# A change to a kernel

A Trainium2 kernel in raw Bass. Each change is traced through the code before it is run; then its result is given, and at the end why.

## The inputs

From the reference program:

~~~python
kernel_name = 'mk_decoder_preln_d4_seqx_r8_0bc415'
~~~

The reference program's inputs, by name, type and shape:

~~~text
x: float32 [8, 56, 128]
ctx_1024: float32 [8, 1500, 128]
mask_BxS2_ik0: int32 [8, 1500]
L0_attn_in_proj_w: float32 [384, 128]
L0_attn_in_proj_b: float32 [384]
L0_attn_out_w: float32 [128, 128]
L0_attn_out_b: float32 [128]
L0_attn_lin1_w: float32 [512, 128]
L0_attn_lin1_b: float32 [512]
L0_attn_lin2_w: float32 [128, 512]
L0_attn_lin2_b: float32 [128]
L0_attn_ln1_g: float32 [128]
L0_attn_ln1_b: float32 [128]
L0_attn_ln2_g: float32 [128]
L0_attn_ln2_b: float32 [128]
L0_xattn_Wq: float32 [128, 128]
L0_xattn_Wkv: float32 [256, 128]
L0_xattn_Wout: float32 [128, 128]
L0_ffn_ln_g: float32 [128]
L0_ffn_ln_b: float32 [128]
L0_ffn_Wq: float32 [128, 1024]
L0_ffn_Wk: float32 [128, 1024]
L0_ffn_Wv: float32 [128, 1024]
L0_ffn_q_scale: float32 [16, 1, 64]
L0_ffn_k_scale: float32 [16, 1, 64]
L0_ffn_Wo: float32 [1024, 128]
L0_ffn_gate_w: float32 [128, 8]
L0_ffn_gate_b: float32 [8]
L0_ffn_w1: float32 [8, 128, 512]
L0_ffn_b1: float32 [8, 512]
L0_ffn_w2: float32 [8, 512, 128]
L0_ffn_b2: float32 [8, 128]
L1_attn_norm1_w: float32 [128]
L1_attn_Wq: float32 [128, 128]
L1_attn_Wk: float32 [128, 128]
L1_attn_Wv: float32 [128, 128]
L1_attn_beta_w: float32 [128, 1]
L1_attn_beta_b: float32 [1]
L1_attn_Wo: float32 [128, 128]
L1_attn_alpha_logit: float32 [128]
L1_attn_norm2_w: float32 [128]
L1_attn_w_gate: float32 [128, 256]
L1_attn_w_up: float32 [128, 256]
L1_attn_w_down: float32 [256, 128]
L1_ffn_Wg: float32 [128, 8]
L1_ffn_W1: float32 [8, 128, 512]
L1_ffn_b1: float32 [8, 512]
L1_ffn_W2: float32 [8, 512, 128]
L1_ffn_b2: float32 [8, 128]
L2_attn_w_norm: float32 [128]
L2_attn_W_in: float32 [512, 128]
L2_attn_W_dt: float32 [256, 256]
L2_attn_b_dt: float32 [256]
L2_attn_W_out: float32 [128, 256]
L2_xattn_q_w: float32 [128, 128]
L2_xattn_q_b: float32 [128]
L2_xattn_k_w: float32 [128, 128]
L2_xattn_k_b: float32 [128]
L2_xattn_v_w: float32 [128, 128]
L2_xattn_v_b: float32 [128]
L2_ffn_weight: float32 [128, 128]
L3_attn_time_decay: float32 [64]
L3_attn_time_first: float32 [64]
L3_attn_W_key: float32 [64, 128]
L3_attn_W_value: float32 [64, 128]
L3_attn_W_output: float32 [128, 64]
L3_attn_W_shift: float32 [128, 128]
L3_attn_shift_gate: float32 [128]
L3_attn_ln_w: float32 [128]
L3_attn_ln_b: float32 [128]
L3_xattn_Wq: float32 [128, 128]
L3_xattn_bq: float32 [128]
L3_xattn_Wk: float32 [128, 128]
L3_xattn_bk: float32 [128]
L3_xattn_Wv: float32 [128, 128]
L3_xattn_bv: float32 [128]
L3_xattn_Wo: float32 [128, 128]
L3_xattn_bo: float32 [128]
L3_ffn_router: float32 [128, 8]
L3_ffn_experts_gate: float32 [8, 128, 64]
L3_ffn_experts_up: float32 [8, 128, 64]
L3_ffn_experts_down: float32 [8, 64, 128]
L3_ffn_shared_gate: float32 [128, 128]
L3_ffn_shared_up: float32 [128, 128]
L3_ffn_shared_down: float32 [128, 128]
~~~

## The kernel

This version passes the check below. Parts that the changes do not touch are left out, as marked.

~~~python
import concourse.bass as bass
from concourse import mybir
from contextlib import ExitStack
import math
import numpy as np
B, S, D = 8, 56, 128
T = B * S
SK = 1500
KP, KJ = 125, 12
E, F = 8, 512
# ... lines 11 to 16 stand in the diff
    ("ident", 128), ("mean", 128), ("ones", 128), ("half", 128),
    ("fold", S), ("blk8", 16), ("blk16", 32), ("headmask", 16), ("causal", S),
    ("iota", 8), ("reset", T), ("inlow", TT), ("inup", TT), ("offlow", TT), ("upper", TT),
    ("hadamard", 128),
    ("l0a_q", 128), ("l0a_k", 128), ("l0a_v", 128), ("l0a_out", 128), ("l0a_w1", F), ("l0a_w2", F),
    ("l0x_q", 128), ("l0x_qr", 128), ("l0x_k", 128), ("l0x_kr", 128), ("l0x_v", 128), ("l0x_out", 128),
    ("l0f_gate", 8), ("l0f_b1", E * FC),
# ... lines 24 to 52 left out
NBIG = sum(n for _, n in BIG0)
XL = [
    dict(name="l0x", hd=16, G=4, R=32, K1=128, K2=128, halves=1, rope=True, scale=0.25, valid=0),
    dict(name="l2x", hd=8, G=8, R=16, K1=65, K2=97, halves=2, rope=False, scale=1 / math.sqrt(8), valid=1),
    dict(name="l3x", hd=8, G=8, R=16, K1=65, K2=97, halves=2, rope=False, scale=8 ** -0.5, valid=2),
]
MASKROW, SHIFTROW = 64, 96
def slots(cfg):
    two = cfg["halves"] == 2
    out = []
    for s in range(KJ):
        scores = [2 * s, 2 * s + 1] if two else [s]
        if two:
            maxima = [3 * (s - 1) + k for k in range(3)] if 1 <= s <= 8 else []
        else:
            maxima = [2 * (s - 3) + k for k in range(2)] if 3 <= s <= 8 else []
        other = []
        if s < 3:
            other = [("V", s)] + ([("F", 0)] if s == 0 else [])
        elif cfg["rope"] and s < 6:
            other = [("T", s - 3)]
        elif cfg["rope"] and s < 9:
            other = [("K", s - 6), ("R", s - 6)]
        elif cfg["rope"] and s == 9:
            other = [("G", 0)]
        elif s < 6:
            other = [("K", s - 3)]
        if s == 9:
            other = other + [("DG", 0)]
# ... lines 82 to 87 stand in the diff
    def at(self, L, b, k=0):
        return b * self.per[L] + (B * sum(self.per[:L]) + k)
UNITS = Count(KJ, 2 * KJ, 2 * KJ)
MAXES = Count(12, 24, 24)
ONE, THREE, SHIFTS = Count(1, 1, 1), Count(3, 3, 3), Count(1, 2, 2)
LAG = 3
KUSES = Count(6, 3, 3)
# ... lines 95 to 97 left out
NORM_AT = {name: n + 1 for n, (name, _) in enumerate(NORMS)}
MEAN_AT = {name: sum(c for _, c in NORMS[:n + 1]) for n, (name, _) in enumerate(NORMS)}
def build(nc, small, big0, big1, ctx, mrow, mcol, rope, out, scratch):
    f32, f16, bf16 = mybir.dt.float32, mybir.dt.float16, mybir.dt.bfloat16
    i32, u32 = mybir.dt.int32, mybir.dt.uint32
    ALU, ACT, AX = mybir.AluOpType, mybir.ActivationFunctionType, mybir.AxisListType
    kscr, qscr, mscr, cscr = scratch
    es = ExitStack()
    with es:
# ... lines 107 to 109 left out
        def sem(name):
            if name not in made:
                made[name] = es.enter_context(nc.semaphore(name))
            return made[name]
        W = sb("W", [128, NSMALL])
        WB = sb("WB", [128, NBIG])
        def w(name, a=0, n=None, p=128, p0=0):
            o, m = LATE_AT[name] if name in LATE_AT else AT[name]
            return (WB if name in LATE_AT else W)[p0:p, o + a:o + a + (m - a if n is None else n)]
# ... lines 119 to 124 left out
        X = w("x")
        IDN = w("ident")
        Y = sb("Y", [128, T])
        Z = sb("Z", [128, T])
        XC = sb("XC", [128, T])
        SQ = sb("SQ", [128, T])
        RS = sb("RS", [128, T])
        KS = sb("KS", [128, 2, 12000 + 288], f16)
        KS32 = KS[:, :, :].rearrange("p a n -> p (a n)").bitcast(f32)
        R = sb("R", [128, 2 * KJ * D + 2 * SK + SK])
        CT = R[0:KP, 0:2 * KJ * D].rearrange("p (a j d) -> p a j d", a=2, j=KJ)
        KHL = R[:, 2 * KJ * D:2 * KJ * D + 2 * SK].bitcast(f16).rearrange(
            "p (a h n) -> p a h n", a=2, h=2)
        CTT = R[:, 2 * KJ * D + 2 * SK:]
        VA = sb("VA", [KP, 2, KJ * 264], f16)
        QS = sb("QS", [128, 2, 1024], f16)
        QH = sb("QH", [128, 2, T], f16)
        PH = sb("PH", [KP, 4, 8, SP2], f16)
        PL = sb("PL", [KP, 4, 8, SP2], f16)
        PR = (XC, SQ)
        MX = sb("MX", [128, 2, 24])
        MM = sb("MM", [128, 2, 8])
        DG = sb("DG", [128, 1024], f16)
        RD = sb("RD", [128, 2, 8])
        OM = sb("OM", [128, 2, 2, 128])
        VC = sb("VC", [KP, 2, KJ])
        VALID = sb("VALID", [KP, 3, B, KJ])
        AO = sb("AO", [128, 1 + B, S])
        GC = sb("GC", [128, B, 128])
        SEL96 = sb("SEL96", [128, 128], f16)
        ONE16 = sb("ONE16", [128, KP], f16)
        IDH = sb("IDH", [128, 128], f16)
        PS = es.enter_context(nc.psum_tensor("PS", [128, 8, 512], f32))
# ... lines 158 to 160 left out
        def link(eng, name, ins):
            chains[name] = chains.get(name, 0) + 1
            ins.then_inc(sem(name), 1)
            eng.wait_ge(sem(name), chains[name])
        def one(i):
            return bass.ds(i, 1)
# ... lines 167 to 169 left out
        V, A, G, PE = nc.vector, nc.scalar, nc.gpsimd, nc.tensor
        def mm(out_, l, r, start=True, stop=True, skip=False):
            return PE.matmul(out_, l, r, start=start, stop=stop, skip_group_check=skip)
        CLEAR = 1
        def norm_pe(pe, name, src, ready):
            if dict(NORMS)[name]:
                pe.wait_ge(*ready)
                mm(bank(0), w("mean"), src).then_inc(sem("mean_ready"), 1)
            pe.wait_ge(sem("square_ready"), NORM_AT[name])
            mm(bank(1), w("mean"), SQ[:, :]).then_inc(sem("var_ready"), 1)
        def norm_act(act, name, src, eps, ready=None):
            if dict(NORMS)[name]:
                act.wait_ge(sem("centred"), MEAN_AT[name])
                src = XC[:, :]
            else:
                act.wait_ge(*ready)
            A.activation(SQ[:, :], src, ACT.Square).then_inc(sem("square_ready"), 1)
            act.wait_ge(sem("var_ready"), NORM_AT[name])
            link(act, "act_chain", A.activation(RS[:, :], bank(1), ACT.Ln, bias=eps))
            A.activation(RS[:, :], RS[:, :], ACT.Exp, scale=-0.5).then_inc(sem("rstd_ready"), 1)
        def norm_dve(dve, name, src, dst, gain=None, shift=None):
            if dict(NORMS)[name]:
                dve.wait_ge(sem("mean_ready"), MEAN_AT[name])
                V.tensor_tensor(XC[:, :], src, bank(0), ALU.subtract).then_inc(sem("centred"), 1)
                src = XC[:, :]
            dve.wait_ge(sem("rstd_ready"), NORM_AT[name])
            if gain is None:
                V.tensor_tensor(dst, src, RS[:, :], ALU.mult).then_inc(sem("norm_ready"), 1)
            elif shift is None:
                V.scalar_tensor_tensor(dst, src, gain, RS[:, :], ALU.mult, ALU.mult).then_inc(sem("norm_ready"), 1)
# ... lines 200 to 202 left out
        def normed(eng, name):
            eng.wait_ge(sem("norm_ready"), NORM_AT[name])
        def x_is(n):
            return sem("x_ready"), n + 1
# ... lines 207 to 214 left out
        def l0a_pe(pe):
# ... lines 216 to 224 left out
            def scores(b):
# ... lines 226 to 256 left out
        def l0a_act(act):
            norm_act(act, "l0a", X, 1e-5)
            act.wait_ge(sem("l0a_proj"), 2)
            A.activation(k0, bank(3), ACT.Identity, bias=w("l0a_bk")).then_inc(sem("l0a_kv"), 1)
            act.wait_ge(sem("l0a_proj"), 3)
            A.activation(v0.rearrange("p (a n) -> p a n", a=2), PS[0:S, 4:6, :], ACT.Copy).then_inc(sem("l0a_kv"), 1)
            for b in range(B):
                act.wait_ge(sem("l0a_less"), b + 1)
                A.activation(SM[0:S, b % 2, :], SM[0:S, b % 2, :], ACT.Exp).then_inc(sem("l0a_exp"), 1)
            act.wait_ge(sem("l0a_pv"), B)
            for n in range(2):
                A.activation(OG[:, n * 512:(n + 1) * 512], PS[0:S, 2 + n, :], ACT.Gelu).then_inc(sem("l0a_gelu"), 1)
            norm_act(act, "l0a_1", None, 1e-5)
            for f in range(FC):
                act.wait_ge(sem("l0a_up"), f + 1)
                A.activation(H4[:, f, :], bank((2, 3, 6, 7)[f]), ACT.Gelu, bias=w("l0a_b1", f, 1)).then_inc(sem("l0a_h"), 1)
# ... lines 273 to 281 left out
        def l0a_dve(dve):
# ... lines 283 to 285 left out
            def less(b):
# ... lines 287 to 291 left out
                V.tensor_tensor(SM[0:S, b % 2, :].rearrange("p (a h t) -> p a h t", a=2, h=8), ps,
                                bc(M16.rearrange("p (a h) -> p a h", a=2).unsqueeze(3), S, 2, 8, S),
                                ALU.subtract).then_inc(sem("l0a_less"), 1)
            less(0)
            for b in range(B):
# ... lines 297 to 301 left out
                link(dve, "dve_chain", V.tensor_reduce(
                    D16, SM[0:S, b % 2, :].rearrange("p (h t) -> p h t", h=16), AX.X, ALU.add))
# ... lines 304 to 318 left out
        ROPE_K = KS[:, 0, 6144:6144 + 6000].bitcast(f32)
        ROPE_Q = sb("ROPE_Q", [128, 2, S])
        SR = sb("SR", [128, 2, 512], f16)
        KT = KS[:, 1, 6144:6144 + 6000].bitcast(f32).rearrange("p (c r n) -> p c r n", c=3, r=2)
# ... lines 323 to 327 left out
        def folds(L, n):
            return L * (B + 1) + n
        CTX = R[:, 0:2 * SK].rearrange("p (a k) -> p a k", a=2)
        def features(L, u):
            return CTX[:, u, :] if L else CTT
        K_HALF = [(4, 5, 5), (0, 5, 5)]
        Q_DMAS, C_DMAS = (8, 8, 8), (1, 1, 1)
        def va(cfg, u):
            return VA[:, u, 0:KJ * cfg["G"] * (4 * cfg["hd"] + 1)].rearrange(
                "p (j g n) -> p j g n", j=KJ, g=cfg["G"])
        def ks(cfg, u, k=128):
            return KS[0:k, u, 0:cfg["G"] * SK].rearrange("p (g n) -> p g n", g=cfg["G"])
        def qs(cfg, u):
            return QS[:, u, 0:cfg["G"] * 128].rearrange("p (g h t) -> p g h t", g=cfg["G"], h=2)
        def steps(eng, L, step):
            step(-1, 0, -2, False, False, True)
            step(-1, 1, -1, False, True, True)
            with eng.Fori(0, 3) as i:
                for u in range(2):
# ... lines 347 to 352 stand in the diff
            sp.wait_ge(sem("q_split"), L + 1)
            sp.dma_start(qscr, QH[:, :, :]).then_inc(sem("q_out"), 16)
            sp.wait_ge(sem("q_out"), 16 * (L + 1))
            def stack_k(i, u, b, half):
                gs = cfg["G"] // cfg["halves"]
                g0 = half * gs
                done = sem(f"k_in{u}{half}")
                for n in range(4):
                    sp.dma_start(ks(cfg, u)[cfg["R"] * n:cfg["R"] * (n + 1), g0:g0 + gs, :],
                                 kscr[u, :, n % 2, :].rearrange("(g p) n -> p g n", p=cfg["R"])[:, g0:g0 + gs, :]
                                 ).then_inc(done, 16)
                if cfg["valid"]:
                    sp.dma_start(ks(cfg, u)[MASKROW:MASKROW + 1, g0:g0 + gs, :],
                                 bc(mscr[cfg["valid"] - 1, one(b), :].unsqueeze(1), 1, gs, SK)).then_inc(done, 16)
            def step(i, u, b, has_d, has_c, has_b):
                if has_b:
                    ic, uc = later(i, u, 2)
                    if L == 0:
                        if has_d:
                            sp.wait_ge(sem("t_ready"), THREE.at(L, b + 1))
                            sp.wait_ge(sem("g_ready"), ONE.at(L, b + 1))
                        sp.dma_start(CT[:, uc, :, :], ctx[one(b + 2)].rearrange("o (p j) d -> (o p) j d", j=KJ)
                                     ).then_inc(sem(f"ctx_in{uc}"), 16)
                    else:
                        if has_d:
                            sp.wait_ge(sem("v_ready"), THREE.at(L, b + 1))
                        sp.dma_start(CTX[:, uc, :], cscr[one(b + 2)].rearrange("o d k -> (o d) k")
                                     ).then_inc(sem(f"ctx_in{uc}"), 16)
                if has_c:
                    ic, uc = later(i, u, 1)
                    if has_d:
                        sp.wait_ge(sem("s_ready"), UNITS.at(L, b, CLEAR))
# ... lines 385 to 389 left out
                    for h in range(2):
                        for n in range(4):
                            r0 = cfg["R"] * n + cfg["hd"] * h
                            src = qscr[:, n // 2, bass.ds((b + 1) * S, S)].rearrange(
                                "(g h p) t -> h p g t", h=2, p=cfg["hd"])[h]
                            sp.dma_start(qs(cfg, uc)[r0:r0 + cfg["hd"], :, h, 0:S], src
                                         ).then_inc(sem(f"q_in{uc}"), 16)
                if has_b:
                    ic, uc = later(i, u, 2)
                    if L == 0:
                        sp.wait_ge(sem("t_copied"), THREE.at(L, b + 3))
                        sp.dma_start(cscr[one(b + 2)].rearrange("o d k -> (o d) k"), CTT).then_inc(sem("ctt_out"), 16)
                    if cfg["rope"]:
                        sp.wait_ge(sem("k_split"), THREE.at(L, b + 3))
                    else:
                        sp.wait_ge(sem("k_free"), KUSES.at(L, b + 3))
                    if has_d:
                        for half in range(cfg["halves"]):
                            sp.wait_ge(sem(f"k_in{u}{half}"), dma_at(L, i, K_HALF[half]))
                    sp.dma_start(kscr[uc], KHL[:, uc, :, :]).then_inc(sem(f"k_out{uc}"), 16)
                    if cfg["halves"] == 2:
                        sp.wait_ge(sem(f"k_out{uc}"), dma_at(L, ic, C_DMAS))
                        if has_d:
                            sp.wait_ge(sem("s_ready"), UNITS.at(L, b, KJ + CLEAR))
                        stack_k(ic, uc, b + 2, 0)
            for b in range(-2, B - 1):
                step(b // 2, b % 2, b, b >= 0, b >= -1, b < B - 2)
            if L == 0:
# ... lines 418 to 424 stand in the diff
            mm(bank(2), w(nm + "_q"), Y[:, :]).then_inc(sem("q_proj"), 1)
            if cfg["rope"]:
                mm(bank(3), w(nm + "_qr"), Y[:, :]).then_inc(sem("q_proj"), 1)
            pe.wait_ge(sem("q_split"), L + 1)
            if L == 0:
                pe.wait_ge(sem("sel_ready"), 1)
# ... lines 431 to 482 stand in the diff
                    for k in range(4):
                        g = half * 4 + k
                        dst = PS[0:KP, 3 + m % 3, k * 112:(k + 1) * 112].rearrange("p (h t) -> p h t", h=2)
                        last = mm(dst, ks(cfg, u, cfg["K2"])[:, g, j * KP:(j + 1) * KP],
                                  qs(cfg, u)[0:cfg["K2"], g, :, 0:S], True, not cfg["rope"])
                        if cfg["rope"]:
# ... lines 489 to 491 left out
                def pv_unit(m):
                    half, j = divmod(m, KJ)
                    pe.wait_ge(sem("l_ready"), UNITS.at(L, b, m + 1 + 2))
                    for k in range(4):
                        g = half * 4 + k
                        mm(PS[:, 6, g * wide:(g + 1) * wide], PH[:, m % 4, 2 * k:2 * k + 2, :],
                           va(cfg, u)[:, j, g, :], j == 0 and g == 0, False, True)
                        last = mm(PS[:, 6, g * wide:g * wide + 2 * hd + 1], PL[:, m % 4, 2 * k:2 * k + 2, :],
                                  va(cfg, u)[:, j, g, 0:2 * hd + 1], False, j == KJ - 1, True)
                    last.then_inc(sem("p_ready"), 1)
                def max_unit(c):
                    g, third = divmod(c, 3)
                    if c == 0:
                        pe.wait_ge(sem(f"q_in{u1}"), dma_at(L, i1, Q_DMAS))
# ... lines 506 to 513 stand in the diff
                    pe.wait_ge(sem("sh_copied"), SHIFTS.at(L, b + 1))
                units = 12 * cfg["halves"]
                for scores, maxima, other in slots(cfg):
                    if has_d:
                        for m in scores:
                            score_unit(m)
                            if m >= LAG:
                                pv_unit(m - LAG)
                    if has_c:
                        for c in maxima:
# ... lines 524 to 542 stand in the diff
                i1, u1 = later(i, u, 1)
                i2, u2 = later(i, u, 2)
                for scores, maxima, other in slots(cfg):
                    if has_d:
                        for m in scores:
                            act.wait_ge(sem("s_ready"), UNITS.at(L, b, m + 1 + CLEAR))
                            act.wait_ge(sem("p_ready"), UNITS.at(L, b, m - 3 + 4))
                            A.activation(PH[:, m % 4, :, 0:S],
                                         PS[0:KP, 3 + m % 3, 0:T].rearrange("p (h t) -> p h t", h=8), ACT.Exp)
                            act.wait_ge(sem("l_ready"), UNITS.at(L, b, m - 1 + 2))
                            A.activation(PR[m % 2][0:KP, :], PS[0:KP, 3 + m % 3, 0:T], ACT.Exp
                                         ).then_inc(sem("e_ready"), 1)
                    for kind, c in other:
                        if kind == "T" and has_b:
                            act.wait_ge(sem("t_ready"), THREE.at(L, b + 2, c + 1))
# ... lines 558 to 582 stand in the diff
                def by_token(k):
                    return bc(ROPE_Q[:, k, :].unsqueeze(1), 128, B, S)
                dve.wait_ge(sem("rope_in"), 48)
                dve.wait_ge(sem("q_proj"), 1)
                link(dve, "dve_chain", V.tensor_tensor(Z[:, :].rearrange("p (b t) -> p b t", b=B),
                     bank(2).rearrange("p (b t) -> p b t", b=B), by_token(0), ALU.mult))
                dve.wait_ge(sem("q_proj"), 2)
# ... lines 590 to 592 left out
                link(dve, "dve_chain", V.tensor_scalar(Z[:, :], Z[:, :], cfg["scale"], None, ALU.mult))
            else:
                dve.wait_ge(sem("q_proj"), L + 2)
                link(dve, "dve_chain", V.tensor_scalar(Z[:, :], bank(2), w(nm + "_bq"), cfg["scale"], ALU.add, ALU.mult))
            link(dve, "dve_chain", V.tensor_copy(QH[:, 0, :], Z[:, :]))
            V.tensor_tensor(QH[:, 1, :], Z[:, :], QH[:, 0, :], ALU.subtract).then_inc(sem("q_split"), 1)
            def step(i, u, b, has_d, has_c, has_b):
# ... lines 600 to 614 stand in the diff
                            dst = va(cfg, u1)
                            if c == 0:
                                V.tensor_copy(VC[:, u1:u1 + 1, :], VALID[:, cfg["valid"], one(b + 1), :]
                                              ).then_inc(sem("valid_here"), 1)
# ... lines 619 to 625 stand in the diff
                            dve.wait_ge(sem("v_high"), THREE.at(L, b + 1, c + 1))
                            V.tensor_tensor(dst[:, 4 * c:4 * c + 4, :, 2 * hd + 1:wide], v, high, ALU.subtract
# ... lines 628 to 636 stand in the diff
                                    dve.wait_ge(sem("k_split"), THREE.at(L, b + 1, c + 1))
                                dve.wait_ge(sem("k_ready"), KUSES.at(L, b + 2, 2 * c + r + 1))
                                V.tensor_tensor(KT[:, c, r, :], src, ROPE_K[:, r * SK + c * 500:r * SK + (c + 1) * 500],
                                                ALU.mult).then_inc(sem("k_free"), 1)
                            else:
                                dve.wait_ge(sem("kh_ready"), THREE.at(L - 1, b + 2, c + 1))
                                V.scalar_tensor_tensor(KHL[:, u2, 1, c * 500:(c + 1) * 500], src, w(nm + "_bk"),
                                                       KHL[:, u2, 0, c * 500:(c + 1) * 500], ALU.add, ALU.subtract
                                                       ).then_inc(sem("k_free"), 1)
                        if kind == "DG" and has_c:
                            dve.wait_ge(sem("m_done"), MAXES.at(L, b + 2, 3))
                            V.tensor_reduce(MM[:, u1, 0:G_], MX[:, u1, 0:3 * G_].rearrange("p (g c) -> p g c", c=3),
                                            AX.X, ALU.max, negate=True).then_inc(sem("mm_done"), 1)
                            dve.wait_ge(sem("mm_done"), ONE.at(L, b + 2))
                            V.tensor_tensor(DG[:, 0:G_ * 128].rearrange("p (g n) -> p g n", g=G_),
                                            bc(IDH[:, :].unsqueeze(1), 128, G_, 128),
                                            bc(MM[:, u1, 0:G_].unsqueeze(2), 128, G_, 128), ALU.mult
                                            ).then_inc(sem("dg_ready"), 1)
                if has_d:
                    pv = PS[:, 6, 0:G_ * wide].rearrange("p (g n) -> p g n", g=G_)
                    om = OM[:, u, :, :].rearrange("p a (g n) -> p a g n", g=G_)
                    dve.wait_ge(sem("p_ready"), UNITS.at(L, b + 1, 4))
                    V.reciprocal(RD[:, u, 0:G_], pv[:, :, 2 * hd])
                    V.tensor_copy(om[:, 0], pv[:, :, 0:2 * hd]).then_inc(sem("om_half"), 1)
                    dve.wait_ge(sem("om_half"), OM_STEPS.at(L, b, 1))
                    V.tensor_tensor(om[:, 1], bc(w("blk8" if hd == 8 else "blk16").unsqueeze(1), 128, G_, 2 * hd),
                                    bc(RD[:, u, 0:G_].unsqueeze(2), 128, G_, 2 * hd), ALU.mult)
                    V.tensor_tensor(om[:, 0], om[:, 0], pv[:, :, 2 * hd + 1:wide], ALU.add).then_inc(sem("om_half"), 1)
                    dve.wait_ge(sem("om_half"), OM_STEPS.at(L, b, 2))
# ... lines 666 to 690 stand in the diff
                                pool.wait_ge(sem(f"k_out{u2}"), dma_at(L, i, C_DMAS))
                            G.tensor_tensor(hi, KT[:, c, 0, :], KT[:, c, 1, :], ALU.add).then_inc(sem("k_high"), 1)
                            pool.wait_ge(sem("k_high"), THREE.at(L, b + 2, c + 1))
                            G.tensor_tensor(KT[:, c, 0, :], KT[:, c, 0, :], KT[:, c, 1, :], ALU.add
                                            ).then_inc(sem("k_whole"), 1)
                            pool.wait_ge(sem("k_whole"), THREE.at(L, b + 2, c + 1))
                            G.tensor_tensor(lo, KT[:, c, 0, :], hi, ALU.subtract).then_inc(sem("k_split"), 1)
            steps(pool, L, step)
        def l0x_end_pe(pe):
            pe.wait_ge(sem("f_copied"), folds(0, B + 1))
            mm(bank(2), w("l0x_out"), AO[:, 1:, :]).then_inc(sem("l0x_o"), 1)
# ... lines 702 to 705 left out
        GB = KS32[:, 0:E * T].rearrange("p (e t) -> p e t", e=E)
        HR = KS32[:, 4096:4096 + 3 * T].rearrange("p (a t) -> p a t", a=3)
# ... lines 708 to 712 left out
        def moe_pe(pe, nm, hin):
            pe.wait_ge(sem("router_cf"), ROUTER_AT[nm])
            for e in range(E):
                if e >= 2:
                    pe.wait_ge(sem("moe_gb"), MOE_AT[nm] * E + e - 1)
                mm(bank(2 + e % 2), bc(w("ident", e, 1, 8), 8, 128), CF[:, :]).then_inc(sem("moe_bc"), 1)
            def down(m):
                pe.wait_ge(sem("moe_hg"), MOE_AT[nm] * E * FC + m + 1)
                mm(bank(6), wb("w2", m * 128, 128), HR[:, m % 3, :], m == 0, False).then_inc(sem("moe_dn"), 1)
            pe.wait_ge(sem("moe_gb"), MOE_AT[nm] * E + E)
            for m in range(E * FC):
                if m >= 4:
                    pe.wait_ge(sem("moe_hid"), MOE_AT[nm] * E * FC + m - 3)
# ... lines 726 to 730 left out
            mm(bank(6), w(nm + "_b2", 0, 128, 8), CF[:, :], False, True).then_inc(sem("moe_sum"), 1)
        def moe_act(act, nm, func):
            for m in range(E * FC):
                act.wait_ge(sem("moe_up"), MOE_AT[nm] * E * FC + m + 1)
                if m >= 3:
                    act.wait_ge(sem("moe_dn"), MOE_AT[nm] * E * FC + m - 2)
                A.activation(HR[:, m % 3, :], bank(2 + m % 4), func, bias=w(nm + "_b1", m, 1)
                             ).then_inc(sem("moe_hid"), 1)
        def moe_dve(dve, nm):
            for e in range(E):
                dve.wait_ge(sem("moe_bc"), MOE_AT[nm] * E + e + 1)
                V.tensor_copy(GB[:, e, :], bank(2 + e % 2)).then_inc(sem("moe_gb"), 1)
            dve.wait_ge(sem("moe_gb"), MOE_AT[nm] * E + E)
            for m in range(E * FC):
                dve.wait_ge(sem("moe_hid"), MOE_AT[nm] * E * FC + m + 1)
                V.tensor_tensor(HR[:, m % 3, :], HR[:, m % 3, :], GB[:, m // FC, :], ALU.mult
                                ).then_inc(sem("moe_hg"), 1)
        def router_pe(pe, nm, hin, weights, bias=None):
# ... lines 749 to 754 left out
        def to_experts_pe(pe, nm, mats):
            pe.wait_ge(sem("router_route"), ROUTER_AT[nm])
# ... lines 757 to 762 left out
        def softmax_dve(dve, nm, top=False):
            dve.wait_ge(sem("router_logits"), ROUTER_AT[nm])
            link(dve, "dve_chain", V.tensor_copy(TK[:, 0], PS[0:TT, 7, 0:32].rearrange("p (j e) -> p j e", j=NT)))
            link(dve, "dve_chain", V.tensor_reduce(TS[:, 0, :], TK[:, 0], AX.X, ALU.max))
            V.tensor_tensor(TK[:, 1], TK[:, 0], col(0), ALU.subtract).then_inc(sem("router_gless"), 1)
# ... lines 768 to 776 left out
            dve.wait_ge(sem("router_gexp"), ROUTER_AT[nm])
            link(dve, "dve_chain", V.tensor_reduce(TS[:, 1, :], TK[:, 1], AX.X, ALU.add))
            link(dve, "dve_chain", V.reciprocal(TS[:, 1, :], TS[:, 1, :]))
        def softmax_act(act, nm):
            act.wait_ge(sem("router_gless"), ROUTER_AT[nm])
            A.activation(TK[:, 1], TK[:, 1], ACT.Exp).then_inc(sem("router_gexp"), 1)
# ... lines 783 to 789 left out
        def l0f_pe(pe):
# ... lines 791 to 810 left out
            def scores(b):
# ... lines 812 to 854 left out
        def l0f_act(act):
            norm_act(act, "l0f", X, 1e-5)
            norm_act(act, "l0f_1", None, 1e-5)
            def inverse(m):
# ... lines 859 to 862 left out
                A.activation(RR[:, m % 2, :], RR[:, m % 2, :], ACT.Exp, scale=-0.5).then_inc(sem("l0f_rs"), 1)
            for m in range(16):
# ... lines 865 to 867 left out
                A.activation(RQ[:, m % 2, :], bank(2 + m % 2), ACT.Square).then_inc(sem("l0f_sq"), 1)
# ... lines 869 to 871 left out
            for b in range(B):
# ... lines 873 to 878 left out
                A.activation(SB2[:, b % 2, :], SB2[:, b % 2, :], ACT.Exp).then_inc(sem("l0f_e"), 1)
# ... lines 880 to 886 left out
        def l0f_pool(pool):
            pool.wait_ge(*x_is(2))
            G.memset(QK[:, 0:8, :, S:SP2], 0.0).then_inc(sem("l0f_clear"), 1)
        def l0f_dve(dve):
# ... lines 891 to 899 left out
            def less(b):
# ... lines 901 to 908 left out
                V.tensor_tensor(s, s, bc(m8.unsqueeze(2), 128, 8, S), ALU.subtract).then_inc(sem("l0f_sb"), 1)
# ... lines 910 to 990 left out
        def l1a_act(act):
# ... lines 992 to 994 left out
            A.activation(SQ[:, :], bank(2), ACT.Square).then_inc(sem("l1a_ksq"), 1)
            act.wait_ge(sem("l1a_proj"), 2)
            A.activation(AL[:, 0:1], w("l1a_alpha"), ACT.Sigmoid).then_inc(sem("l1a_gates"), 1)
            A.activation(lbt, bank(3), ACT.Sigmoid, bias=w("l1a_bb")).then_inc(sem("l1a_gates"), 1)
            act.wait_ge(sem("l1a_kss"), 1)
            A.activation(lnr, bank(6), ACT.Sqrt).then_inc(sem("l1a_norm"), 1)
            norm_act(act, "l1a_2", Z[:, :], 1e-6, (sem("l1a_sb"), 13))
            for n in range(2):
                act.wait_ge(sem("l1a_mlp"), 2 * n + 2)
                A.activation(piece(n), bank(2 + n), ACT.Silu).then_inc(sem("l1a_silu"), 1)
        def l1a_dve(dve):
# ... lines 1006 to 1023 left out
            def done(k):
# ... lines 1025 to 1080 left out
        def l1x_act(act):
            norm_act(act, "l1x", X, 1e-5)
            act.wait_ge(sem("l1x_less"), 1)
            A.activation(LX, LX, ACT.Exp, scale=1 / math.sqrt(D)).then_inc(sem("l1x_e"), 1)
        def l1x_dve(dve):
# ... lines 1086 to 1089 left out
            V.tensor_tensor(LX.rearrange("p (a b n) -> p a b n", a=2, b=4), LXP,
                            bc(m8.rearrange("p (a b) -> p a b", a=2).unsqueeze(3), S, 2, 4, 128),
                            ALU.subtract).then_inc(sem("l1x_less"), 1)
# ... lines 1093 to 1154 left out
        def l2a_act(act):
            norm_act(act, "l2a", X, 1e-5)
            norm_act(act, "l2a_1", Y[:, :], 1e-5, (sem("norm_ready"), NORM_AT["l2a"]))
            for n in range(4):
                act.wait_ge(sem("l2a_uz"), n + 1)
                A.activation(r(n), bank(2 + n), ACT.Silu).then_inc(sem("l2a_silu"), 1)
            for n in range(2):
                act.wait_ge(sem("l2a_dt"), n + 1)
                A.activation(r(4 + n), bank(6 + n), ACT.Sigmoid, bias=w("l2a_bdt", n, 1)).then_inc(sem("l2a_lam"), 1)
# ... lines 1164 to 1176 left out
        def l2x_end_dve(dve):
            dve.wait_ge(sem("f_copied"), folds(1, B + 1))
# ... lines 1179 to 1183 left out
        def l2f_pe(pe):
# ... lines 1185 to 1190 left out
            PE.transpose(PS[:, 3, 0:128], R[:, 512:640], IDN).then_inc(sem("l2f_t"), 1)
# ... lines 1192 to 1239 left out
        def l3a_act(act):
            A.activation(GD[:, 0:1], w("l3a_gate"), ACT.Sigmoid).then_inc(sem("l3a_vecs"), 1)
            A.activation(GD[0:ST, 2:3], w("l3a_first", p=ST), ACT.Exp).then_inc(sem("l3a_vecs"), 1)
            A.activation(GD[0:ST, 3:4], w("l3a_decay", p=ST), ACT.Exp).then_inc(sem("l3a_vecs"), 1)
# ... lines 1244 to 1246 left out
            A.activation(R[0:ST, 0:T], bank(3, T, ST), ACT.Sigmoid).then_inc(sem("l3a_sig"), 1)
            act.wait_ge(sem("l3a_sig"), 1)
            act.wait_ge(sem("l3a_neg"), 1)
            A.activation(R[0:ST, 0:T], R[0:ST, 0:T], ACT.Exp, scale=VEC[0:ST, 0:1]).then_inc(sem("l3a_sig"), 1)
# ... lines 1251 to 1273 left out
        def l3x_end_dve(dve):
            dve.wait_ge(sem("f_copied"), folds(2, B + 1))
# ... lines 1276 to 1305 left out
        def l3f_act(act):
            norm_act(act, "l3f", X, 1e-5)
            softmax_act(act, "l3f")
            for n in range(5):
# ... lines 1310 to 1312 left out
                A.activation(r(2 * (n % 2)), bank(2 if n % 2 else 5), ACT.Silu).then_inc(sem("l3f_silu"), 1)
# ... lines 1314 to 1335 left out
        KT32 = VA[:, 0, 0:2 * B * KJ].bitcast(i32)
        R16 = R[0:8, SK:2 * SK].bitcast(f16).rearrange("p (v k) -> p v k", v=2)
        @block.sync
        def _(sp):
# ... lines 1340 to 1342 left out
            sp.dma_start(R[0:8, 0:SK].bitcast(i32), mrow).then_inc(sem("mask_in"), 16)
            sp.dma_start(KT32, mcol).then_inc(sem("mask_in"), 16)
            for n in range(2):
                sp.dma_start(ROPE_K[:, n * SK:(n + 1) * SK], rope[:, n * SK:(n + 1) * SK]).then_inc(sem("rope_in"), 16)
            sp.dma_start(ROPE_Q[:, :, :], rope[:, 2 * SK:2 * SK + 2 * S].rearrange("p (a t) -> p a t", a=2)
# ... lines 1348 to 1357 left out
            if LAYERS > 5:
                sp.wait_ge(*x_is(3))
# ... lines 1360 to 1366 left out
            sp.wait_ge(*x_is(LAYERS))
# ... lines 1368 to 1370 left out
        def _(pool):
            for ap, value in ((SEL96[:, :], 0.0), (ONE16[:, :], 1.0), (QS[:, :, :], 0.0), (PH[:, :, :, :], 1.0),
                              (PL[:, :, :, :], 0.0), (OM[:, 1, :, :], 0.0)):
                link(pool, "pool_chain", G.memset(ap, value))
            G.memset(SEL96[:, 96:97], 1.0).then_inc(sem("sel_ready"), 1)
            pool.wait_ge(sem("sel_ready"), 1)
            pool.sem_inc(sem("pool_ready"), 1)
            pool.sem_inc(sem("om_ready"), 1)
            pool.sem_inc(sem("qs_clear"), 1)
            pool_layers = [l0a_pool, lambda e: x_pool(e, 0), l0f_pool, None, None, None, None,
                           lambda e: x_pool(e, 1), None, None, lambda e: x_pool(e, 2), None]
            for layer in pool_layers[:LAYERS]:
                if layer:
# ... lines 1384 to 1390 stand in the diff
            V.tensor_copy(IDH[:, :], IDN)
            dve.wait_ge(sem("mask_in"), 32)
            V.tensor_scalar(R16[:, 0, :], R[0:8, 0:SK].bitcast(i32), 0.0, -BIG, ALU.is_gt, ALU.mult
                            ).then_inc(sem("mask_rows"), 1)
            V.tensor_scalar(R16[:, 1, :], R[0:8, 0:SK].bitcast(i32), 0.0, -BIG, ALU.is_equal, ALU.mult
                            ).then_inc(sem("mask_rows"), 1)
            cols = KT32.rearrange("p (b j) -> p b j", b=B)
# ... lines 1398 to 1407 left out
        def _(act):
            act.sem_inc(sem("e_ready"), 3)
            A.preload_act_table_set("natural_log_exp_and_others")
            act.wait_ge(*x_is(0))
# ... lines 1412 to 1415 left out
        def _(pe):
            pe.sem_inc(sem("s_ready"), CLEAR)
            pe.sem_inc(sem("p_ready"), 4)
# ... lines 1419 to 1423 left out
def constants():
    c = {}
    eye = np.eye(128, dtype=np.float32)
    c["ident"] = eye
    c["mean"] = np.full((128, 128), 1 / 128, np.float32)
    c["ones"] = np.ones((128, 128), np.float32)
    c["half"] = np.kron(np.eye(2), np.ones((64, 64))).astype(np.float32)
    row = np.arange(128)
    c["fold"] = (row[:, None] % SP2 == np.arange(S)[None]).astype(np.float32)
    c["blk8"] = (row[:, None] // SP2 == np.arange(16)[None] // 8).astype(np.float32)
    c["blk16"] = (row[:, None] // SP2 == np.arange(32)[None] // 16).astype(np.float32)
    c["headmask"] = (row[:, None] // 8 == np.arange(16)[None]).astype(np.float32)
    q = row[:, None] % SP2
    c["causal"] = np.where((np.arange(S)[None] > q) & (q < S), -1e9, 0).astype(np.float32)
    c["iota"] = np.tile(np.arange(8, dtype=np.float32), (128, 1))
    c["reset"] = np.tile((np.arange(T) % S != 0).astype(np.float32), (128, 1))
    t, s = row[:, None], np.arange(TT)[None]
    same, near = t // S == s // S, t // 7 == s // 7
    c["inlow"] = -((t > s) & near).astype(np.float32)
    c["inup"] = -((t < s) & near).astype(np.float32)
# ... lines 1444 to 1450 left out
def rope_tables():
# ... lines 1452 to 1458 left out
    order = (np.arange(KP)[None, :] * KJ + np.arange(KJ)[:, None]).reshape(-1)
    parts = [cos[:, order], sin[:, order], cos[:, :S], sin[:, :S]]
    return np.ascontiguousarray(np.concatenate([np.tile(a, (8, 1)) for a in parts], 1), dtype=np.float32)
# ... lines 1462 to 1539 left out
~~~

## The check

Each version is built for the chip and then run in the instruction-level simulator with its race detector on. The run must end, and the outputs must be finite and agree with the reference within bounds. A version can fail by a data race, a semaphore race, a deadlock, NaN or inf, wrong values, a read of memory that it has not written, or a refusal by the build. The simulator fills memory that was never written with NaN and refuses most reads of bytes that still belong to an earlier tile.

## Change 1, to the kernel above

~~~diff
--- before.py
+++ after.py
@@ -11,6 +11,7 @@
 FC = F // 128
 TT, NT = 112, 4
 SP2 = 64
+ONE_ONE = float(np.array([1, 1], np.float16).view(np.float32)[0])
 BIG = 60000.0
 SMALL = [
     ("x", T),
@@ -82,6 +83,9 @@
         out.append((scores, maxima, other))
     out.append(([], [], [("SH", c) for c in range(cfg["G"] // 4)]))
     return out
+def short_banks(cfg):
+    order = [use for _, _, other in slots(cfg) for use in other if use[0] != "DG"]
+    return {use: (7, 2)[n % 2] for n, use in enumerate(order)}
 class Count:
     def __init__(self, *per):
         self.per = per
@@ -347,6 +351,10 @@
                     step(i, u, i * 2 + u, True, True, True)
             step(3, 0, 6, True, True, False)
             step(3, 1, 7, True, False, False)
+        def low_unit(eng, unit, L, b, m):
+            eng.wait_ge(sem("e_ready"), UNITS.at(L, b, m + 1 + 3))
+            unit.tensor_tensor(PL[:, m % 4, :, 0:S], PR[m % 2][0:KP, :].rearrange("p (h t) -> p h t", h=8),
+                               PH[:, m % 4, :, 0:S], ALU.subtract).then_inc(sem("l_ready"), 1)
         def x_sp(sp, L):
             cfg = XL[L]
             sp.wait_ge(sem("qs_clear"), L + 1)
@@ -418,7 +426,7 @@
                 sp.wait_ge(sem("ctt_out"), 16 * B)
         def x_pe(pe, L):
             cfg = XL[L]
-            nm, hd = cfg["name"], cfg["hd"]
+            nm, hd, banks = cfg["name"], cfg["hd"], short_banks(cfg)
             wide = 4 * hd + 1
             norm_pe(pe, nm, X, x_is((1, 7, 10)[L]))
             normed(pe, nm)
@@ -431,52 +439,55 @@
             def step(i, u, b, has_d, has_c, has_b):
                 i1, u1 = later(i, u, 1)
                 i2, u2 = later(i, u, 2)
-                before = []
+                before = {7: [], 2: []}
                 if has_d:
-                    before = [(sem("sh_copied"), SHIFTS.at(L, b + 1))]
+                    before[7] = [(sem("sh_copied"), SHIFTS.at(L, b + 1))]
+                    before[2] = [(sem("g_copied"), ONE.at(L, b + 2))] if cfg["rope"] and has_c else before[7][:]
                 elif has_c:
-                    before = [(sem("g_copied"), ONE.at(L, 1)) if cfg["rope"] else (sem("k_free"), KUSES.at(L, 1))]
-                def use7(kind, c):
-                    for k in before:
+                    before[7] = [(sem("k_free"), KUSES.at(L, 1))]
+                    before[2] = [(sem("g_copied"), ONE.at(L, 1)) if cfg["rope"] else before[7][0]]
+                def short(kind, c):
+                    n = banks[kind, c]
+                    for k in before[n]:
                         pe.wait_ge(*k)
                     if kind == "V":
                         if L == 0:
                             pe.wait_ge(sem("t_copied"), THREE.at(L, b + 2))
                         for k in range(4):
                             j = 4 * c + k
-                            last = mm(PS[0:KP, 7, k * 128:(k + 1) * 128], features(L, u1)[:, j * KP:(j + 1) * KP],
+                            last = mm(PS[0:KP, n, k * 128:(k + 1) * 128], features(L, u1)[:, j * KP:(j + 1) * KP],
                                       w(nm + "_v"))
                         last.then_inc(sem("v_ready"), 1)
-                        before[:] = [(sem("v_copied"), THREE.at(L, b + 1, c + 1))]
+                        before[n] = [(sem("v_copied"), THREE.at(L, b + 1, c + 1))]
                     elif kind == "T":
                         if c == 0:
                             pe.wait_ge(sem(f"ctx_in{u2}"), dma_at(L, i2, C_DMAS))
                         for k in range(4):
-                            last = PE.transpose(PS[:, 7, k * KP:(k + 1) * KP], CT[:, u2, 4 * c + k, :], IDN[0:KP, 0:KP])
+                            last = PE.transpose(PS[:, n, k * KP:(k + 1) * KP], CT[:, u2, 4 * c + k, :], IDN[0:KP, 0:KP])
                         last.then_inc(sem("t_ready"), 1)
-                        before[:] = [(sem("t_copied"), THREE.at(L, b + 2, c + 1))]
+                        before[n] = [(sem("t_copied"), THREE.at(L, b + 2, c + 1))]
                     elif kind in "KR":
                         if L == 0:
                             pe.wait_ge(sem("t_copied"), THREE.at(L, b + 2, c + 1))
                         elif c == 0:
                             pe.wait_ge(sem(f"ctx_in{u2}"), dma_at(L, i2, C_DMAS))
-                        mm(PS[:, 7, 0:500], w(nm + ("_k" if kind == "K" else "_kr")),
+                        mm(PS[:, n, 0:500], w(nm + ("_k" if kind == "K" else "_kr")),
                            features(L, u2)[:, c * 500:(c + 1) * 500]).then_inc(sem("k_ready"), 1)
-                        n = 2 * c + (kind == "R") + 1 if cfg["rope"] else c + 1
-                        before[:] = [(sem("k_free"), KUSES.at(L, b + 2, n))]
+                        done = 2 * c + (kind == "R") + 1 if cfg["rope"] else c + 1
+                        before[n] = [(sem("k_free"), KUSES.at(L, b + 2, done))]
                     elif kind == "G":
                         for j in range(KJ):
-                            last = mm(PS[:, 7, 0:128], CT[:, u2, j, :], CT[:, u2, j, :], j == 0, j == KJ - 1)
+                            last = mm(PS[:, n, 0:128], CT[:, u2, j, :], CT[:, u2, j, :], j == 0, j == KJ - 1)
                         last.then_inc(sem("g_ready"), 1)
-                        before[:] = [(sem("g_copied"), ONE.at(L, b + 3))]
+                        before[n] = [(sem("g_copied"), ONE.at(L, b + 3))]
                     elif kind == "SH":
                         pe.wait_ge(sem("dg_ready"), ONE.at(L, b + 2))
-                        mm(PS[:, 7, :], SEL96[:, :], DG[:, c * 512:(c + 1) * 512]).then_inc(sem("sh_ready"), 1)
-                        before[:] = [(sem("sh_copied"), SHIFTS.at(L, b + 1, c + 1))]
+                        mm(PS[:, n, :], SEL96[:, :], DG[:, c * 512:(c + 1) * 512]).then_inc(sem("sh_ready"), 1)
+                        before[n] = [(sem("sh_copied"), SHIFTS.at(L, b + 1, c + 1))]
                     elif kind == "F":
                         pe.wait_ge(sem("om_ready"), ONE.at(L, b, CLEAR))
-                        mm(PS[:, 7, 0:S], OM[:, 1 - u, 1, :], w("fold")).then_inc(sem("f_ready"), 1)
-                        before[:] = [(sem("f_copied"), folds(L, b + 1))]
+                        mm(PS[:, n, 0:S], OM[:, 1 - u, 1, :], w("fold")).then_inc(sem("f_ready"), 1)
+                        before[n] = [(sem("f_copied"), folds(L, b + 1))]
                 def score_unit(m):
                     half, j = divmod(m, KJ)
                     pe.wait_ge(sem("e_ready"), UNITS.at(L, b, m - 2 + 3))
@@ -506,8 +517,8 @@
                         pe.wait_ge(sem(f"k_in{u1}0"), dma_at(L, i1, K_HALF[0]))
                     if c == 12:
                         pe.wait_ge(sem(f"k_in{u1}1"), dma_at(L, i1, K_HALF[1]))
-                    pe.wait_ge(sem("m_done"), MAXES.at(L, b + 1, c - 2 + 3))
-                    mm(PS[:, third, 0:500], QS[0:cfg["K1"], u1, g * 128:(g + 1) * 128],
+                    pe.wait_ge(sem("m_done"), MAXES.at(L, b + 1, c - 1 + 2))
+                    mm(PS[:, c % 2, 0:500], QS[0:cfg["K1"], u1, g * 128:(g + 1) * 128],
                        ks(cfg, u1, cfg["K1"])[:, g, third * 500:(third + 1) * 500]).then_inc(sem("m_ready"), 1)
                 if has_d:
                     pe.wait_ge(sem("v_copied"), THREE.at(L, b + 1))
@@ -524,19 +535,19 @@
                             max_unit(c)
                     for kind, c in other:
                         if kind != "SH" and {"V": has_c, "F": has_d, "DG": False}.get(kind, has_b):
-                            use7(kind, c)
+                            short(kind, c)
                 for k in range(LAG):
                     if has_d:
                         pv_unit(units - LAG + k)
                     if has_c and k < cfg["G"] // 4:
-                        use7("SH", k)
+                        short("SH", k)
             steps(pe, L, step)
             pe.wait_ge(sem("f_copied"), folds(L, B))
             pe.wait_ge(sem("om_ready"), ONE.at(L, B, CLEAR))
-            mm(PS[:, 7, 0:S], OM[:, 1, 1, :], w("fold")).then_inc(sem("f_ready"), 1)
+            mm(PS[:, 2, 0:S], OM[:, 1, 1, :], w("fold")).then_inc(sem("f_ready"), 1)
         def x_act(act, L):
             cfg = XL[L]
-            nm = cfg["name"]
+            nm, banks = cfg["name"], short_banks(cfg)
             norm_act(act, nm, None, 1e-5)
             act.wait_ge(sem("pool_ready"), 1)
             def step(i, u, b, has_d, has_c, has_b):
@@ -558,25 +569,25 @@
                             if c == 0 and has_c:
                                 act.wait_ge(sem("v_ready"), THREE.at(L, b + 1, 3))
                                 act.wait_ge(sem("ctt_out"), (b + 2) * 16)
-                            A.activation(CTT[:, c * 500:(c + 1) * 500], PS[:, 7, 0:500], ACT.Copy
+                            A.activation(CTT[:, c * 500:(c + 1) * 500], PS[:, banks[kind, c], 0:500], ACT.Copy
                                          ).then_inc(sem("t_copied"), 1)
                         if kind == "K" and has_b and not cfg["rope"]:
                             act.wait_ge(sem("k_ready"), KUSES.at(L, b + 2, c + 1))
                             if has_d:
                                 act.wait_ge(sem(f"k_out{u2}"), dma_at(L, i, C_DMAS))
-                            A.activation(KHL[:, u2, 0, c * 500:(c + 1) * 500], PS[:, 7, 0:500], ACT.Identity,
-                                         bias=w(nm + "_bk")).then_inc(sem("kh_ready"), 1)
+                            A.activation(KHL[:, u2, 0, c * 500:(c + 1) * 500], PS[:, banks[kind, c], 0:500],
+                                         ACT.Identity, bias=w(nm + "_bk")).then_inc(sem("kh_ready"), 1)
                         if kind == "G" and has_b:
                             act.wait_ge(sem("g_ready"), ONE.at(L, b + 3))
-                            A.activation(GC[:, one(b + 2), :], PS[:, 7:8, 0:128], ACT.Copy).then_inc(sem("g_copied"), 1)
+                            A.activation(GC[:, one(b + 2), :], PS[:, one(banks[kind, c]), 0:128], ACT.Copy).then_inc(sem("g_copied"), 1)
                         if kind == "SH" and has_c:
                             act.wait_ge(sem("sh_ready"), SHIFTS.at(L, b + 1, c + 1))
                             row = SR[96:97, u1, :] if cfg["rope"] else QS[96:97, u1, c * 512:(c + 1) * 512]
-                            A.activation(row, PS[96:97, 7, :], ACT.Copy).then_inc(sem("sh_copied"), 1)
+                            A.activation(row, PS[96:97, banks[kind, c], :], ACT.Copy).then_inc(sem("sh_copied"), 1)
             steps(act, L, step)
         def x_dve(dve, L):
             cfg = XL[L]
-            nm, G_, hd = cfg["name"], cfg["G"], cfg["hd"]
+            nm, G_, hd, banks = cfg["name"], cfg["G"], cfg["hd"], short_banks(cfg)
             wide = 4 * hd + 1
             norm_dve(dve, nm, X, Y[:, :])
             if cfg["rope"]:
@@ -600,15 +611,13 @@
                 i1, u1 = later(i, u, 1)
                 i2, u2 = later(i, u, 2)
                 for scores, maxima, other in slots(cfg):
-                    if has_d:
+                    if has_d and L == 0:
                         for m in scores:
-                            dve.wait_ge(sem("e_ready"), UNITS.at(L, b, m + 1 + 3))
-                            V.tensor_tensor(PL[:, m % 4, :, 0:S], PR[m % 2][0:KP, :].rearrange("p (h t) -> p h t", h=8),
-                                            PH[:, m % 4, :, 0:S], ALU.subtract).then_inc(sem("l_ready"), 1)
+                            low_unit(dve, V, L, b, m)
                     if has_c:
                         for c in maxima:
                             dve.wait_ge(sem("m_ready"), MAXES.at(L, b + 1, c + 1))
-                            V.tensor_reduce(MX[:, u1, c:c + 1], PS[:, c % 3, 0:500], AX.X, ALU.max
+                            V.tensor_reduce(MX[:, u1, c:c + 1], PS[:, c % 2, 0:500], AX.X, ALU.max
                                             ).then_inc(sem("m_done"), 1)
                     for kind, c in other:
                         if kind == "V" and has_c:
@@ -619,7 +628,7 @@
                                 dve.wait_ge(sem("valid_here"), ONE.at(L, b + 2))
                                 V.tensor_copy(dst[:, :, :, 2 * hd], bc(VC[:, u1, :].unsqueeze(2), KP, KJ, G_))
                             dve.wait_ge(sem("v_ready"), THREE.at(L, b + 1, c + 1))
-                            v = PS[0:KP, 7, :].rearrange("p (j g n) -> p j g n", j=4, g=G_)
+                            v = PS[0:KP, banks[kind, c], :].rearrange("p (j g n) -> p j g n", j=4, g=G_)
                             high = dst[:, 4 * c:4 * c + 4, :, 0:2 * hd]
                             V.tensor_tensor(high, v, bc(VC[:, u1, 4 * c:4 * c + 4].unsqueeze(2).unsqueeze(3),
                                                         KP, 4, G_, 2 * hd), ALU.mult).then_inc(sem("v_high"), 1)
@@ -628,9 +637,9 @@
                                             ).then_inc(sem("v_copied"), 1)
                         if kind == "F" and has_d:
                             dve.wait_ge(sem("f_ready"), folds(L, b + 1))
-                            V.tensor_copy(AO[:, one(b), :], PS[:, 7:8, 0:S]).then_inc(sem("f_copied"), 1)
+                            V.tensor_copy(AO[:, one(b), :], PS[:, one(banks[kind, c]), 0:S]).then_inc(sem("f_copied"), 1)
                         if kind in "KR" and has_b:
-                            src = PS[:, 7, 0:500]
+                            src = PS[:, banks[kind, c], 0:500]
                             if cfg["rope"]:
                                 r = int(kind == "R")
                                 if has_c and r == 0:
@@ -666,25 +675,27 @@
                     V.tensor_tensor(om[:, 1], om[:, 0], om[:, 1], ALU.mult).then_inc(sem("om_ready"), 1)
             steps(dve, L, step)
             dve.wait_ge(sem("f_ready"), folds(L, B + 1))
-            V.tensor_copy(AO[:, B:B + 1, :], PS[:, 7:8, 0:S]).then_inc(sem("f_copied"), 1)
+            V.tensor_copy(AO[:, B:B + 1, :], PS[:, 2:3, 0:S]).then_inc(sem("f_copied"), 1)
         def x_pool(pool, L):
             cfg = XL[L]
+            if L == 1:
+                pool.wait_ge(*x_is(6))
+                for u in range(2):
+                    link(pool, "pool_chain", G.memset(KS32[64:128, u * 6144:u * 6144 + 4 * SK], 0.0))
+                    link(pool, "pool_chain", G.memset(KS32[96:97, u * 6144:u * 6144 + 4 * SK], ONE_ONE))
+                    link(pool, "pool_chain", G.memset(QS[:, u, :], 0.0))
+                    link(pool, "pool_chain", G.memset(QS[64:65, u, :], BIG))
             if L:
                 pool.wait_ge(*x_is((1, 7, 10)[L]))
-                if L == 1:
-                    for u in range(2):
-                        link(pool, "pool_chain", G.memset(KS[64:128, u, 0:8 * SK], 0.0))
-                        link(pool, "pool_chain", G.memset(KS[96:97, u, 0:8 * SK], 1.0))
-                        link(pool, "pool_chain", G.memset(QS[:, u, :], 0.0))
-                        link(pool, "pool_chain", G.memset(QS[64:65, u, :], BIG))
                 pool.sem_inc(sem("qs_clear"), 1)
-            if not cfg["rope"]:
-                return
             def step(i, u, b, has_d, has_c, has_b):
                 i2, u2 = later(i, u, 2)
                 for scores, maxima, other in slots(cfg):
+                    if has_d and L:
+                        for m in scores:
+                            low_unit(pool, G, L, b, m)
                     for kind, c in other:
-                        if kind == "K" and has_b:
+                        if kind == "K" and has_b and L == 0:
                             hi, lo = (KHL[:, u2, r, c * 500:(c + 1) * 500] for r in range(2))
                             pool.wait_ge(sem("k_free"), KUSES.at(L, b + 2, 2 * c + 2))
                             if has_d:
@@ -1384,7 +1395,7 @@
                     layer(pool)
         @block.vector
         def _(dve):
-            dve.sem_inc(sem("m_done"), 3)
+            dve.sem_inc(sem("m_done"), 2)
             dve.sem_inc(sem("l_ready"), 2)
             dve.wait_ge(sem("small_in"), 32)
             dve.sem_inc(sem("x_ready"), 1)
~~~

### Trace

1. The diff, in order.
- `ONE_ONE`: two fp16 ones packed in one fp32 value.
- `short_banks`: each short use alternates between PSUM banks 7 and 2.
- `low_unit`: the PL subtract, shared by DVE and Pool; waits `e_ready`, increments `l_ready`.
- x_pe: `use7` becomes `short`, with a `before` list per bank; V, T, K, R, G, SH and F all move.
- max_unit: wait `c - 2 + 3` becomes `c - 1 + 2`; bank `third` becomes `c % 2`.
- Final F: bank 2.
- x_act: T, K, G and SH read `banks[kind, c]`.
- x_dve: `low_unit` only for L == 0; max reads bank `c % 2`; V, F, K and R read the mapped bank; final AO from bank 2.
- x_pool: clears move after `x_is(6)`, through KS32; `low_unit` on Pool for L of 1 and 2; step now runs for every L.
- Vector block: `m_done` is seeded with 2, formerly 3.

2. Bank map for L = 0. `slots` gives V0, F0, V1, V2, T0, T1, T2, K0, R0, K1, R1, K2, R2, G0, SH0 (DG is filtered out). Alternating yields V0 7, F0 2, V1 7, V2 2, T0 7, T1 2, T2 7, K0 2, R0 7, K1 2, R1 7, K2 2, R2 7, G0 2, SH0 7. Scores keep banks 3 to 5, PV keeps 6, maxima use 0 and 1. The sets are disjoint.

3. Does bank 2 still hold the query projection when T1 first writes it? `bank(2)` received `_q`, and DVE reads it before it increments `q_split`. PE executes `pe.wait_ge(sem("q_split"), L + 1)` before any step, which closes this.

4. First trip, b = -2, only has_b. T0 (bank 7) and T1 (bank 2) have empty lists. T2 on bank 7 waits `t_copied` 1, K0 on bank 2 waits `t_copied` 2, R0 on bank 7 waits `t_copied` 3. K1 on bank 2 waits `k_free` 1, R1 waits 2, K2 waits 3, R2 waits 4, and G0 on bank 2 waits 5, K2's own release. Each bank's previous reader is covered.

5. Second trip, b = -1, has_c and has_b. `before[7]` is `k_free` at KUSES.at(0, 1) = 6, which is R2's release. `before[2]` is `g_copied` at ONE.at(0, 1) = 1, which is G0's. V0 waits for 6, V1 for `v_copied` 1, V2 for `g_copied` 1. T0 on bank 7 waits `v_copied` 2, and T1 on bank 2 waits `v_copied` 3. No unordered reuse appears here.

6. Maxima at the same step. The batch is b + 1 = 0, and MAXES.at(0, 0, c + 1) = c + 1. For c = 0 the wait is 1 and for c = 1 it is 2; the seed of 2 meets both. For c = 2 the wait is 3, so one reduce, c = 0, must be finished; it is the last reader of bank 0. For c = 11 the wait is 12, which means ten reduces, c = 0 to 9, and bank 1's last reader was c = 9. Two-deep rotation is consistent with a seed of 2. Across batches 12 and 24 are even, so parity is kept.

7. Every other wait on `m_done` has to be held against the new seed. The printed one is in x_dve, kind DG:
`dve.wait_ge(sem("m_done"), MAXES.at(L, b + 2, 3))`.
It lies between the hunk at old 628 to 636 and the one at old 666, so it is unchanged and keeps the offset 3.
Its value at b = -1, L = 0: MAXES.at(0, 1, 3) = 12 + 3 = 15.

8. How high can `m_done` be there? The seed gives 2. For the one-half layer `maxima` is `2 * (s - 3) + k` for s of 3 to 8, so c = 0 to 11, twelve reduces, each with `.then_inc(sem("m_done"), 1)`. DG sits at s == 9, after all twelve on the DVE queue. The count is 2 + 12 = 14. The wait asks for 15. Under the old seed it was 3 + 12 = 15, exactly met, which also shows that no left-out line adds an increment by that point.

9. Could a later increment supply the missing one? All printed increments of `m_done` are issued by DVE, and the next is the reduce for c = 0 of the following batch, behind this very wait in the same instruction stream. The stream runs in program order, so that reduce is never issued. Before[7] cannot matter, nor can Pool: neither touches `m_done`. The queue stops here on every schedule.

10. What follows for the others: `mm_done` and `dg_ready` never rise. PE stops in SH at `pe.wait_ge(sem("dg_ready"), ONE.at(L, b + 2))`, ACT stops on `sh_ready`, and the later steps never start. The run cannot end.

11. Does anything fail before that? The layer-0 self attention and its norms are not edited. Pool in L = 0 has `has_d and L` false, so it does only the K work as before. `low_unit` on DVE needs has_d, first true at b = 0, past the stall. The first SH is behind the stall too.

12. Remaining places, briefly. KS32 is 12288 fp32 per partition; the slices `u * 6144` to `u * 6144 + 6000` stay inside each half and match 12000 fp16. The Pool operands of `low_unit` are PL, PR and PH, all SBUF, so the rule in the Trainium skill's PSUM page that GpSimd cannot touch PSUM is kept. Whether `x_is(6)` comes after the last users of KS and QS in the layers between rests on left-out lines, and is reached only after the stall. `one(banks[...])` selects one bank, the same shape as `7:8`. The build has no new operand in the printed lines that looks illegal.

13. Ranking. The only certain fault is the DG wait: 15 required, 14 attainable, with DVE as its own sole supplier. It comes at L = 0, b = -1, in the first batch's shift computation, ahead of all the Pool changes. The forecast is a deadlock.

Verdict before the run: it deadlocks (chance of passing: 2 in 100).

### Result

The version deadlocked.

~~~text
DeadlockException: Deadlock detected!
simulate(): machine quiescent with 10 timeline(s) still parked — deadlock:
  Core 0: DVE waits for an instruction of its own.
  The program has branches, so an instruction said to be still to come may never run.
  Core 0: DVE is stuck at I-1692 (TensorReduce, kernel.py:657): m_done (Sem142) is 14 and must be >= 15. DVE I-1764 (TensorReduce, kernel.py:620) would add 1, but comes 28 instructions after this wait, on the same engine; 227 more instructions would add to it.
  Core 0: PE is stuck at I-6650 (Matmult, kernel.py:176): dg_ready (Sem167) is 0 and must be >= 1. DVE I-1694 (TensorTensor, kernel.py:660) would add 1, but comes 1 instruction after I-1692, where DVE is stuck; 11 more instructions would add to it.
  Core 0: SP is stuck at I-114 (DMACopy, kernel.py:409): t_copied (Sem110) is 6 and must be >= 9. ACT I-4072 (Activation, kernel.py:572) would add 1, but comes 22 instructions after I-4015, where ACT is stuck; 5 more instructions would add to it.
  Core 0: ACT is stuck at I-4015 (Activation, kernel.py:586): sh_ready (Sem241) is 0 and must be >= 1. PE I-6650 (Matmult, kernel.py:176) would add 1, but PE is stuck at it; 19 more instructio
~~~

## Trying a fix

Steps 7 to 9 found this fault: DVE I-1692 waits for `m_done` of 15 where only 14 can arrive, and I-1764 stands behind it. A repair lowers the DG offset to the new seed; restoring seed 3 would release banks 0 and 1 too early.

~~~diff
--- before.py
+++ after.py
@@ -654,5 +654,5 @@
                                                        ).then_inc(sem("k_free"), 1)
                         if kind == "DG" and has_c:
-                            dve.wait_ge(sem("m_done"), MAXES.at(L, b + 2, 3))
+                            dve.wait_ge(sem("m_done"), MAXES.at(L, b + 2, 2))
                             V.tensor_reduce(MM[:, u1, 0:G_], MX[:, u1, 0:3 * G_].rearrange("p (g c) -> p g c", c=3),
                                             AX.X, ALU.max, negate=True).then_inc(sem("mm_done"), 1)
~~~

DG now asks for 12 + 2 = 14, exactly all twelve reduces; layers with 24 maxima match likewise. With `low_unit` on Pool, `l_ready` no longer orders bank 6 after DVE, but F waits `om_ready` in slot 0, before the first PV unit. The remaining risk is the earlier clear of KS and QS after `x_is(6)`, which likely overlaps left-out l2a lines. A pass is expected. Chance of passing: 86 in 100.

The patched version passed the check.

The pass confirms that the DG wait can now be met and that, in the simulator, no second fault was hidden behind it; the patched version was not run on a chip. The patch cures the fault: `mm_done` still follows all twelve or 24 reduces, with no added order and nothing of the change given up. That the earlier clears overlap l2a work stays a guess at left-out lines. No other printed wait needs mending.

## Why change 1 failed

The deciding rule comes from the code: the seed plus the increments that are not held behind a wait must reach the value that it asks for. In `c - 1 + 2` the 2 counts the seed; in the DG wait that part was still 3. Before the change, the seed of 3 protected the DG line.

A chip would be harmed too: the Trainium skill's page on debugging hangs names unsatisfiable semaphore waits as a cause of hangs.

The trace in hindsight. The forecast of the trace was right; steps 8 and 9 decided it.

Step 10 is false in "the later steps never start". SP is stuck at `t_copied` >= 9, which is THREE.at(0, b + 3) with b = 0, so SP had entered the next step.

Step 8 is false in "which also shows that no left-out line adds an increment by that point": a surplus would meet a >= wait as well. The message's 14 settles that point.

Step 12 left the place of `x_is(6)` open on left-out lines; the patched version keeps the moved clears, and its pass shows no fault there in the simulator.

To carry over. When a change alters the initial value of a semaphore, find every wait on it, including waits of the engine that increments it outside the edited hunks, and recount each offset against the new seed.
